# A change to a kernel

A Trainium2 kernel in raw Bass. Each change is traced through the code before it is run; then its result is given, and at the end why.

## The inputs

The reference program's inputs, by name, type and shape:

~~~text
L0_attn_x: float32 [2, 512, 256]
L0_attn_w_qkv: float32 [768, 256]
L0_attn_b_qkv: float32 [768]
L0_attn_w_out: float32 [256, 256]
L0_attn_b_out: float32 [256]
L0_ffn_router_w: float32 [8, 256]
L0_ffn_w1: float32 [8, 256, 128]
L0_ffn_w2: float32 [8, 256, 128]
L0_ffn_w3: float32 [8, 128, 256]
L1_attn_W_qkv: float32 [8192, 256]
L1_attn_W_z: float32 [4096, 256]
L1_attn_W_b: float32 [32, 256]
L1_attn_W_a: float32 [32, 256]
L1_attn_conv_w: float32 [8192, 1, 4]
L1_attn_dt_bias: float32 [32]
L1_attn_A_log: float32 [32]
L1_attn_norm_w: float32 [128]
L1_attn_W_out: float32 [256, 4096]
L1_ffn_Wsh_up: float32 [2, 256, 128]
L1_ffn_Wsh_down: float32 [2, 128, 256]
L1_ffn_Wrt_up: float32 [16, 256, 128]
L1_ffn_Wrt_down: float32 [16, 128, 256]
L1_ffn_W_router: float32 [256, 16]
~~~

## The kernel

This version passes the check below. Parts that the changes do not touch are left out, as marked.

~~~python
from contextlib import ExitStack
from itertools import islice
import numpy as np
import concourse.bass as bass
from concourse import mybir
F32 = mybir.dt.float32
BF16 = mybir.dt.bfloat16
F16 = mybir.dt.float16
F32R = mybir.dt.float32r
U32 = mybir.dt.uint32
ALU = mybir.AluOpType
ACT = mybir.ActivationFunctionType
AX = mybir.AxisListType
D = 256
NT = 8
C_ID, C_SEL, C_U, C_ONE, C_X1, C_Y1, C_LV = 0, 128, 256, 384, 512, 640, 768
LEVELS = range(2, 8)
C_IO = C_LV + 6 * 64
C_P = C_IO + 32
C_END = C_P + 1
HK = 16
NU = 4 * HK
RS = 1024.0
RCS = 2
TILES = 2 * 1024 // 128 + 15
GROUPS = (TILES + 3) // 4
def constants():
    i = np.arange(128)
    c = np.zeros((128, C_END), np.float32)
    c[:, C_ID:C_ID + 128] = np.eye(128)
    sel = c[:, C_SEL:C_SEL + 128]
    for h in range(4):
        sel[32 * h + 16, 32 * h:32 * h + 32] = 1.0
    c[:, C_U:C_U + 128] = i[:, None] <= i[None, :]
    c[:, C_ONE:C_ONE + 128] = 1.0
    def below(wd):
        bi, bj = i[:, None] // wd, i[None, :] // wd
        return np.eye(128) - 1.0 * ((bi == bj + 1) & (bj % 2 == 0))
    c[:, C_X1:C_X1 + 128] = below(1)
    c[:, C_Y1:C_Y1 + 128] = below(1).T
    for k in LEVELS:
        wd = 1 << (k - 1)
        c[:, C_LV + 64 * (k - 2):C_LV + 64 * (k - 1)] = below(wd)[:, i // wd % 2 == 0]
    c[:, C_IO:C_IO + 32] = np.arange(32)[None, :]
    c[:, C_P] = i
    return c
STEPS = [(b, g, j) for b in range(2) for g in range(4) for j in range(4)]
STEP = {x: n for n, x in enumerate(STEPS)}
PV_AT = {x: n + 1 for n, x in enumerate(x for x in STEPS if x[2] != 3)}
RANK = {
    "KS": {"ACT": -7.24, "DVE": -21.14, "PE": -0.36}, "KT": {"ACT": 0.02, "PE": -0.35},
    "U": {"ACT": 0.72, "PE": -2.96}, "Vt": {"ACT": -0.19, "PE": 0.11}, "Zt": {"ACT": 0.32, "DVE": 0.16, "PE": 0.59},
    "a": {"DVE": -3.59, "PE": -2.69}, "am": {"POOL": -7.81}, "b": {"ACT": -6.15, "PE": -3.95},
    "c": {"DVE": -0.24, "PE": -0.22}, "cc": {"POOL": -7.94}, "ck": {"ACT": -0.1, "DVE": 0.81, "PE": -1.14},
    "cq": {"ACT": 1.61, "DVE": -0.68, "PE": 1.48}, "crow": {"ACT": -17.3, "PE": -12.1, "SP": -21.48},
    "cum": {"PE": 3.92}, "cv": {"ACT": -2.95, "DVE": 1.64, "PE": 0.02}, "dec": {"ACT": 0.38, "POOL": 12.8},
    "dn": {"DVE": 0.03, "PE": 0.41}, "exd": {"DVE": -3.22, "PE": 0.05}, "exg": {"ACT": -3.8, "PE": -0.25},
    "exv": {"DVE": 1.69, "PE": -0.43}, "fWK": {"POOL": 14.16, "SP": 7.99}, "fWO": {"POOL": 13.63, "SP": 28.89},
    "fWV": {"POOL": 19.12, "SP": 23.09}, "fup": {"POOL": -1.62, "SP": 9.83}, "g0": {"ACT": 4.69},
    "gg": {"DVE": -1.21, "PE": 2.98}, "gram": {"DVE": 1.15, "PE": -0.02}, "gt": {"ACT": -2.48, "PE": 1.13},
    "kn": {"ACT": -0.17, "PE": -1.84, "POOL": 0.51}, "kns": {"ACT": 1.91},
    "ln1": {"ACT": -3.71, "DVE": -7.0, "PE": -9.09}, "max": {"SP": -2.34}, "mk": {"POOL": 2.59}, "nr2": {"DVE": 3.66},
    "nrm": {"DVE": 4.17, "POOL": 2.19}, "oc": {"ACT": -1.54}, "on": {"DVE": 2.5}, "op": {"DVE": 4.17, "PE": 2.53},
    "ot": {"ACT": -10.65, "PE": -6.88}, "ov": {"DVE": -1.85, "PE": 1.43}, "p1": {"DVE": -5.38, "PE": -0.5},
    "pl": {"POOL": -3.6}, "pre": {"ACT": -7.18, "DVE": -0.46}, "pt": {"DVE": -1.74}, "pv": {"PE": 1.9},
    "py": {"POOL": 7.65}, "r": {"DVE": -1.22, "PE": -2.82}, "row": {"SP": 15.41}, "rt": {"DVE": 2.98, "PE": -3.2},
    "rt1": {"DVE": -24.85, "PE": -16.16}, "sc": {"ACT": -0.6, "PE": 0.46}, "so": {"DVE": -1.97, "PE": -8.04},
    "spg": {"POOL": 0.49}, "sq": {"ACT": 2.09, "POOL": 11.04}, "stack": {"SP": -6.05},
    "tn": {"DVE": -1.95, "PE": -4.37}, "tn0": {"DVE": -3.02}, "top": {"ACT": 1.01, "DVE": -12.71},
    "tp": {"ACT": -4.63, "DVE": 0.32}, "up": {"ACT": 1.21, "PE": 0.22}, "w": {"DVE": 0.05, "PE": -1.58},
    "wab": {"PE": 2.1}, "x1": {"DVE": -10.34, "PE": -13.42}, "y": {"DVE": 2.41, "PE": 1.73},
}
class Part:
    def __init__(self, label, eng, cost, after, rank, takes):
        self.label, self.eng, self.cost, self.after, self.rank, self.takes = label, eng, cost, after, rank, takes
        self.gives, self.left, self.due = None, len(after), 0.0
class Plan:
    GRAIN = 0.140
    DELAY = {"PE": 0.22, "DVE": 0.1, "ACT": 0.12, "POOL": 0.15, "SP": 0.1, "DMA": 0.1}
    def __init__(self):
        self.parts = {}
    def add(self, label, rank, *parts, takes=False, gives=None):
        before = []
        for n, (eng, cost, *after) in enumerate(parts):
            after = set(before + [a for a in after if a])
            p = self.parts[label, eng] = Part(label, eng, cost, after,
                                              rank + RANK.get(label[0], {}).get(eng, 0.0), int(takes) if n == 0 else 0)
            before = [(label, eng)]
        p.gives = gives
    def arrange(self):
        then = {}
        for p in self.parts.values():
            for a in p.after:
                then.setdefault(a, []).append(p)
        idle = dict.fromkeys(self.DELAY, 0.0)
        bank_at, spare, held = [0.0] * 8, list(range(8)), {}
        def place(p):
            if p.takes == 2:
                return min(((max(bank_at[b], bank_at[b + 1]), b) for b in spare if b % 2 == 0 and b + 1 in spare),
                           default=None)
            return min(((bank_at[b], b) for b in spare), default=None)
        order, banks = {e: [] for e in idle}, []
        ready = [p for p in self.parts.values() if not p.left]
        while ready:
            first = None
            for p in ready:
                at = max(idle[p.eng], p.due)
                if p.takes:
                    if not place(p):
                        continue
# ... lines 111 to 140 left out
        rank = -100 + 2 * k
# ... lines 142 to 167 left out
        part, no, rank = (4 - j) / 4, 4 * b + g, -190 + 80 * b + n % 16
# ... lines 169 to 209 left out
def ready(b):
    return [(("ln1", 4 * b + 3), "DVE"), (("pv", 1, 3, 3), "PE")]
def plan_prologue(P):
    for b in range(2):
        P.add(("gt", b), -9, ("PE", 1.48, *ready(b), (("spg",), "POOL")), ("ACT", 0.6), takes=True, gives=("gt", b))
        P.add(("gg", b), -9, ("PE", 0.44, (("gt", b), "ACT")), ("DVE", 0.45), takes=True, gives=("gg", b))
    both = [(("gg", b), "DVE") for b in range(2)]
    P.add(("rt1",), -9, ("DVE", 0.2, *both))
    P.add(("pre", 1), -9, ("ACT", 1.9, *both), ("DVE", 1.6))
    P.add(("pre", 2), -9, ("ACT", 3.6, (("pre", 1), "DVE")), ("DVE", 1.0))
    P.add(("pre", 3), -9, ("ACT", 1.7, (("pre", 2), "DVE")), ("DVE", 0.9))
    P.add(("cum",), -9, ("PE", 1.0, (("pre", 3), "DVE")), takes=True)
    P.add(("crow",), -9, ("PE", 0.44, (("pre", 3), "DVE")), ("ACT", 0.5), ("SP", 2.5), takes=True)
    P.parts[("crow",), "ACT"].gives = ("crow",)
    P.add(("pre", 4), -9, ("DVE", 1.6, (("cum",), "PE")), ("ACT", 3.0), gives=("cum",))
    P.add(("pre", 5), -9, ("DVE", 0.6, (("pre", 4), "ACT")))
    P.add(("top", 1), -4, ("DVE", 1.5, (("rt1",), "DVE")), ("ACT", 1.6))
    P.add(("top", 2), -4, ("DVE", 4.5, (("top", 1), "ACT")))
def plan_keys(P, h):
    old = (("y", 4 * (h - 3) + 3), "PE") if h > 2 else None
    rank = [4 * h - 6 + 0.4 * k for k in range(11)]
    for k, (what, b) in enumerate((("ck", 0), ("ck", 1), ("cq", 0), ("cq", 1))):
        to = old if what == "cq" else (("kn", h - 1, b), "PE") if h else None
        x = what, h, b
        P.add(x, rank[k], ("PE", 1.48, (("fWK", h), "POOL"), *(ready(b) if h < 3 else ())), ("ACT", 0.69, to), ("DVE", 2.25),
              takes=True, gives=x)
    for b in range(2):
        P.add(("kn", h, b), rank[4 + 2 * b], ("PE", 0.44, (("ck", h, b), "DVE")), ("ACT", 2.0),
              ("POOL", 1.25, (("kns", h - 1, b), "ACT") if h else None), takes=True)
        P.add(("kns", h, b), rank[5 + 2 * b], ("ACT", 1.5, (("kn", h, b), "POOL"), old), gives=("kn", h, b))
    for b in range(2):
        P.add(("KT", h, b), rank[8 + b], ("PE", 0.44, (("kns", h, b), "ACT")), ("ACT", 0.6, old), takes=True,
              gives=("KT", h, b))
def plan_values(P, h):
    rank = [4 * h - 2 + k / 3 for k in range(12)]
    wv = ("fWV", h), "POOL"
    for k in range(4):
        v, b = divmod(k, 2)
        x = "cv", h, v, b
        P.add(x, rank[k], ("PE", 1.48, wv, *(ready(b) if h < 2 else ())), ("ACT", 0.69, (("Vt", h - 1, b, 1), "PE") if h else None), ("DVE", 2.25),
              takes=True, gives=x)
    for q in range(2):
        for b in range(2):
            x = "Vt", h, b, q
            to = (("KS", 4 * (h - 1) + 2 * q + 1, b), "DVE") if h else None
            P.add(x, rank[4 + 4 * q + b], ("PE", 0.44, (("cv", h, 0, b), "DVE"), (("cv", h, 1, b), "DVE")),
                  ("ACT", 0.6, to), takes=True, gives=x)
        for b in range(2):
            x = "Zt", h, 4 * b + 2 * q
            to = (("on", 4 * (h - 1) + 2 * q + 1), "DVE") if h else None
            P.add(x, rank[6 + 4 * q + b], ("PE", 1.49, wv, *(ready(b) if h < 2 else ())), ("ACT", 0.6, to), ("DVE", 0.69), takes=True, gives=x)
def plan_fetches(P, h):
    P.add(("fWK", h + 2), 4 * h, ("SP", 3.0, (("cq", h, 0), "PE"), (("cq", h, 1), "PE")), ("POOL", 1.9))
    values = [(("cv", h, v, b), "PE") for v in range(2) for b in range(2)] + [(("Zt", h, n), "PE") for n in (0, 2, 4, 6)]
    P.add(("fWV", h + 2), 4 * h, ("SP", 4.5, *values), ("POOL", 3.8))
    P.add(("fWO", h + 2), 4 * h, ("SP", 3.0, (("y", 4 * h + 3), "PE")), ("POOL", 0.7))
def plan_inverse(P, u):
    h, rank = u // 4, u - 2
    def earlier(n, what, eng, *at):
        return ((what, u - n, *at), eng) if u >= n else None
    P.add(("row", u), rank - 1, ("SP", 2.5, (("crow",), "SP"), earlier(RCS, "dec", "ACT")))
# ... lines 271 to 295 left out
    (h, i), rank = divmod(u, 4), u + 0.5
# ... lines 297 to 319 left out
def plan_expert(P, e):
    for b in range(2):
        rank = -2 + (2 * e + b) * 0.5
        to = (("dn", *divmod(2 * e + b - 1, 2), 1), "PE") if e + b else None
        P.add(("up", e, b), rank, ("PE", 1.48, (("fup", e), "POOL"), (("ln1", NT - 1), "DVE")), ("ACT", 3.16, to), takes=True,
              gives=("up", e, b))
        for q in range(2):
            x = "dn", e, b, q
            P.add(x, rank + 0.3, ("PE", 0.86, (("up", e, b), "ACT")), ("DVE", 0.96, (("dn", e - 1, b, q), "DVE") if e else None),
                  takes=True, gives=x)
# ... lines 330 to 335 left out
        rank = 1 + 5.5 * g
# ... lines 337 to 345 left out
        P.add(("su", g), rank + 0.2, ("PE", 1.85, (("sT", g), "ACT"), *[(("sw", t), "DMA") for t in tiles]),
              ("ACT", 3.16, *old), takes=True, gives=("su", g))
# ... lines 348 to 350 left out
    rank = 1 + 5.5 * GROUPS
# ... lines 352 to 360 left out
def order1():
    P = Plan()
# ... lines 363 to 379 left out
NTH = {}
# ... lines 381 to 387 left out
    def __init__(self):
        self.n, self.place, self.prior = [0] * 8, {}, {}
        self.freed = [None] * 8
    def put(self, key, *banks):
        b = banks[0]
        self.n[b] += 1
        self.place[key] = b, self.n[b]
        self.prior[key] = [self.freed[x] for x in banks if self.freed[x]]
        for x in banks:
            self.freed[x] = b, self.n[b]
class Turns:
    def __init__(self, *banks):
        self.banks, self.n = banks, 0
    def next(self):
        self.n += 1
        return self.banks[(self.n - 1) % len(self.banks)]
def place_products():
    B = Banks()
# ... lines 406 to 416 left out
BANKS = place_products()
class Lane:
    def __init__(self, eng):
        self.eng, self.past = eng, {}
    def wait_ge(self, sem, value):
        if self.past.get(sem.name, 0) < value:
            self.past[sem.name] = value
            self.eng.wait_ge(sem, value)
def tiles_of(g):
    return min(4, TILES - 4 * g)
def cols(u):
    h, i = u // 4, u % 4
    return [(32 * (4 * b + i) + 2 * h + v) for b in range(2) for v in range(2)]
def build(nc, A, out):
    with ExitStack() as ctx:
        def sem(name):
            return ctx.enter_context(nc.semaphore(name))
        def sb(name, shape, dt=F32, scope=None):
            return (scope or ctx).enter_context(nc.sbuf_tensor(name, shape, dt))
        ps = ctx.enter_context(nc.psum_tensor("ps", [128, 8, 512], F32))
        s_full = [sem("s_full%d" % b) for b in range(8)]
        s_free = [sem("s_free%d" % b) for b in range(8)]
        def full(*key):
            b, n = BANKS.place[key]
            return s_full[b], n
        def done(*key):
            b, n = BANKS.place[key]
            return s_free[b], n
        def bank(*key):
            return BANKS.place[key][0]
        def room(*key):
            return [(s_free[b], n) for b, n in BANKS.prior[key]]
        def twins(first, second, shape):
            here = ExitStack()
            a = sb(first, shape, scope=here)
            here.close()
            return a, sb(second, shape, F32R)
# ... lines 454 to 459 left out
        XL = sb("XL", [128, 2, 1024], F32R)
        st = sb("st", [128, NT, D])
        facc = sb("facc", [128, NT, D])
        small = sb("small", [128, 640])
# ... lines 464 to 469 left out
        wab, wabl = twins("wab", "wabl", [128, 2, 80])
# ... lines 471 to 473 left out
        cb = sb("cb", [128, 2, 128], BF16)
# ... lines 475 to 479 left out
        sc = ExitStack()
# ... lines 481 to 483 left out
        QS = sb("QS", [128, 8, 1024], F32R, scope=sc)
        KS = sb("KS", [128, 8, 1024], F32R, scope=sc)
        Mp = sb("Mp", [128, NT, 32], scope=sc)
        MT = sb("MT", [32, 1024], F32R, scope=sc)
        MX = sb("MX", [128, 2, 4, 16], F32R, scope=sc)
# ... lines 489 to 496 left out
        CH = sb("CH", [128, 4, 1024], F32R, scope=sa)
        CL = sb("CL", [128, 4, 1024], F32R, scope=sa)
# ... lines 499 to 501 left out
        OT = sb("OT", [128, 2, 512], scope=sc)
        rB = sb("rB", [128, 2, 512], scope=sc)
        sc.close()
        spread = nc.dram_tensor("spread", (2, 512, 1024), F32, kind="Internal").ap()
        rowmax = nc.dram_tensor("rowmax", (2, 32, 512), F32, kind="Internal").ap()
        crow = nc.dram_tensor("crow", (256, 128), F32, kind="Internal").ap()
        x1d = nc.dram_tensor("x1d", (1024, D), F32, kind="Internal").ap()
        rows_in = nc.dram_tensor("rows_in", (128 * TILES, D), F32, kind="Internal").ap()
        rows_out = nc.dram_tensor("rows_out", (128 * TILES, D), F32, kind="Internal").ap()
        dec = sb("dec", [128, 8, 256])
        beta, logd, cum, Dt, Dp, DC, bE, cumb = (dec[:, k, :] for k in range(8))
# ... lines 513 to 515 left out
        WO = sb("WO", [128, 2, 2, D])
        QC = sb("QC", [128, 3, 1024])
        yk = sb("yk", [128, 1024])
        yv = sb("yv", [128, 2, 1024])
        KT = sb("KT", [128, 3, NT, 128])
        KN = sb("KN", [128, 3, NT, 128])
        V = sb("V1", [128, NT, 256])
        Z = sb("Z", [128, NT, 256])
        E = sb("E", [128, 4, 129])
        PT = sb("PT1", [128, 4, 4, 128])
        M = sb("M", [128, 2, 4, 128])
        MH = sb("MHi", [128, 2, 4, 128], F16)
        LT = sb("LT", [128, 3, 4, 128], F16)
        ML = sb("ML", [128, 3, 4, 128], F16)
        XY = sb("XY", [128, 3, 2, 512], F16)
        ZL = sb("ZL", [128, 6, 4, 128], F16)
        R = sb("R", [128, 4, 128], F16)
        C = sb("C", [128, 4, 128], F16)
        W = sb("W", [128, 2, 4, 128])
        idk = sb("idk", [128, 128])
        id16 = sb("id16", [128, 128], F16)
        RC = sb("RC", [128, RCS, 4, 128])
        S = sb("S", [128, 2, 2, 128])
        RH = sb("RH", [128, 2, 2, 128])
        De = sb("De", [128, 2, 2, 128])
        D2 = sb("D2", [128, 2, 2, 128])
        O = sb("O", [128, 2, 4, 128])
        QO = sb("QSc", [128, 4, 128])
        OGT = sb("OGT", [128, 4, 128])
        sq = sb("sq", [128, 2, 128])
# ... lines 546 to 548 left out
        up, upl = twins("up", "upl", [128, 2, 2, 128])
# ... lines 550 to 555 left out
        XS = st[:, 4:8, :].rearrange("p n d -> p (n d)").rearrange("p (c t) -> p c t", c=2)
# ... lines 557 to 559 left out
        GT = O[:].rearrange("p a l t -> p (a l t)")[0:80, :]
        GA = PT[:].rearrange("p a l t -> p (a l t)")[:, 0:640].rearrange("p (n e) -> p n e", n=NT)
        ss, rn = small[:, 512:520], small[:, 520:528]
        mh = small[:, 536:544]
        so, ro = (small[:, a:a + 8].rearrange("p (s l) -> p s l", s=2) for a in (544, 552))
        idb = ident.unsqueeze(1).broadcast_to((128, 4, 128))
        def spread4(a):
            return a.unsqueeze(1).broadcast_to((128, 4, a.shape[1]))
        def xy(u, k):
            return XY[:, u % 3, k, :].rearrange("p (l t) -> p l t", l=4)
        def half(a, k, odd):
            wd = 1 << (k - 1)
            blocks = "p l (n o t) -> p l n o t" if len(a.shape) == 3 else "p (n o t) -> p n o t"
            a = a.rearrange(blocks, o=2, t=wd)
            return a[:, :, :, odd, :] if len(a.shape) == 5 else a[:, :, odd, :]
        def changed(u, k):
            wd, a = 1 << (k - 1), XY[:, u % 3]
            return bass.AP(a.tensor, a.offset, [a.ap[0], [512 + wd, 2], [2 * wd, 256 // wd], [1, wd]])
        def lv(k):
            wd = 1 << (k - 1)
            m = cst[:, C_LV + 64 * (k - 2):C_LV + 64 * (k - 1)]
            return spread4(m).rearrange("p l (n t) -> p l n t", t=wd)
        def q4(b):
            return ps[:, b, :].rearrange("p (l t) -> p l t", l=4)
        def wide(a, n):
            return a.unsqueeze(2).broadcast_to((128, NT, n))
# ... lines 586 to 615 left out
        TOP = (12,)
# ... lines 617 to 620 left out
        s_raw, s_tap, s_sqk, s_rk, s_rn, s_th, s_wo = (sem(n) for n in (
            "s_raw", "s_tap", "s_sqk", "s_rk", "s_rn", "s_th", "s_wo"))
# ... lines 623 to 625 left out
        def chunked(a):
            return a.rearrange("(c p) n -> p c n", p=128)
        def nth(eng, *x):
            return NTH[eng, x]
        def conv_tile(x):
            kind, h = x[:2]
            b = x[-1]
            at = slice(512 * b, 512 * b + 512)
            if kind == "ck":
                return WKh, WKl, s_sWK, 128, 1, yk[:, at]
            if kind == "cq":
                return WKh, WKl, s_sWK, 0, 0, QC[:, h % 3, at]
            v = x[2]
            return WVh, WVl, s_sWV, 128 * v, 2 + v, yv[:, v, at]
# ... lines 640 to 674 left out
            def fetch(dst, name, h, sems):
                sp.dma_start(dst[:, h % 2], chunked(A[name][h])).then_inc(sems[h % 2], 16)
            def fetch_up(e):
                sp.dma_start(up[:, e % 2], chunked(A["up"][e])).then_inc(d_up[e % 2], 16)
                sp.dma_start(dn_w[:, e % 2], A["down"][e]).then_inc(d_up[e % 2], 16)
# ... lines 680 to 761 left out
        def run_tensor(pe):
            w = Lane(pe)
            def enter(*key):
                for s, n in room(*key):
                    w.wait_ge(s, n)
                return bank(*key)
            def turn(layer, n):
                bk = enter("ln%d" % layer, n)
                w.wait_ge(s_xn[layer], n + 1)
                for c in range(2):
                    m = pe.transpose(ps[:, bk, 128 * c:128 * c + 128], st[:, n, 128 * c:128 * c + 128], ident)
                signal(m, "ln%d" % layer, n)
            def signal(m, *key):
                m.then_inc(full(*key)[0], 1)
            def three(o, wh, wl, xh, xl, c, turned=False):
                for k, (a, b) in enumerate(((wh, xh), (wh, xl), (wl, xh))):
                    if turned:
                        a, b = b, a
                    m = pe.matmul(o, a, b, start=c + k == 0, stop=c == 1 and k == 2)
                return m
            def gate_logits(key, wt, E_):
                bk = enter(*key)
                for n in range(NT):
                    for c in range(2):
                        m = pe.matmul(ps[:, bk, E_ * n:E_ * n + E_], xnT[:, c, 128 * n:128 * n + 128], wt[:, c, :],
                                      start=c == 0, stop=c == 1)
                signal(m, *key)
# ... lines 789 to 808 left out
            for x in ORDER1["PE"]:
# ... lines 810 to 834 left out
                elif what == "p1":
                    b, g, i = x[1:]
                    L = 128 * (i + 1)
# ... lines 838 to 1154 left out
        def run_vector(dve):
            w = Lane(dve)
            def leave(m, *key):
                m.then_inc(done(*key)[0], 1)
            def scaled(layer, n):
                dve.scalar_tensor_tensor(out=st[:, n, :], in0=xt[:, n, :], scalar=mv[:, 2 * n:2 * n + 1],
                                         in1=rs[:, n:n + 1].broadcast_to((128, D)), op0=ALU.subtract,
                                         op1=ALU.mult).then_inc(s_xn[layer], 1)
            def take_logits(key, lg, E_):
                w.wait_ge(*full(*key))
                leave(dve.tensor_copy(lg, ps[:, bank(*key), 0:NT * E_].rearrange("p (n e) -> p n e", e=E_)), *key)
                w.wait_ge(*done(*key))
            def weights_of_logits(lg, E_):
                st_ = s_top[1]
                for n in range(NT):
                    m = dve.max(mx8[:, n, :], lg[:, n, :])
                m.then_inc(st_, 1)
                w.wait_ge(st_, 1)
                dve.tensor_tensor(lg, lg, mx8[:, :, 0:1].broadcast_to((128, NT, E_)), ALU.subtract).then_inc(st_, 1)
            def best_two(layer, lg, c):
                st_ = s_top[layer]
                for n in range(NT):
                    m = dve.max(mx8[:, n, :], lg[:, n, :])
                m.then_inc(st_, 1)
                w.wait_ge(st_, c + 1)
                for n in range(NT):
                    m = dve.max_index(ix8[:, n, :], mx8[:, n, :], lg[:, n, :])
                m.then_inc(st_, 1)
                w.wait_ge(st_, c + 2)
                dve.tensor_copy(top_i, ix8[:, :, 0:2]).then_inc(st_, 1)
# ... lines 1185 to 1198 left out
            def softmax_of_two():
                st_ = s_top[0]
                w.wait_ge(s_topx[0], 1)
                dve.tensor_scalar(top_r, top_d, 1.0, None, ALU.add).then_inc(st_, 1)
                w.wait_ge(st_, 5)
                dve.reciprocal(top_w[:, :, 0], top_r).then_inc(st_, 1)
                w.wait_ge(st_, 6)
                dve.tensor_tensor(top_w[:, :, 1], top_d, top_w[:, :, 0], ALU.mult).then_inc(st_, 1)
# ... lines 1207 to 1286 left out
            def v3(a):
                return a.rearrange("p (n h) -> p n h", n=NT)
            def by_row(a):
                return a.unsqueeze(1).broadcast_to((128, NT, 32))
            for x in ORDER1["DVE"]:
# ... lines 1292 to 1454 left out
                elif what == "dn":
                    e, b, q = x[1:]
                    w.wait_ge(*full(*x))
                    if e:
                        w.wait_ge(*done("dn", e - 1, b, q))
                    for k in range(2):
                        n = 4 * b + 2 * q + k
# ... lines 1462 to 1475 left out
                elif what == "cb":
                    n = x[1]
                    w.wait_ge(d_cb[n % 4], 32 * (n // 4 + 1))
                    w.wait_ge(*done("dn", 1, n // 4, n % 4 // 2))
                    for k in range(2):
                        w.wait_ge(s_cb, 2 * n + k)
# ... lines 1482 to 1494 left out
                elif what in ("gram", "pt"):
                    u = x[1]
                    g4 = ps[:, bank("gram", u), :].rearrange("p (b k t) -> p b k t", b=2, k=2)
                    def both(k):
                        return g4[:, :, k, :].unsqueeze(2).broadcast_to((128, 2, 2, 128))
                    def v22(a):
                        return a.rearrange("p (b v) t -> p b v t", b=2)
                    w.wait_ge(*full("gram", u))
                    w.wait_ge(s_E, nth("ACT", "dec", u))
                    if what == "gram":
                        if u > 1:
                            w.wait_ge(s_ml, nth("POOL", "py", u - 2))
                        dve.tensor_tensor(v22(M[:, u % 2]), both(0), v22(E[:, :, 0:128]), ALU.mult).then_inc(s_m, 1)
                    else:
                        if u > 3:
                            w.wait_ge(*full("so", u - 4, 0))
                            w.wait_ge(*full("so", u - 4, 1))
                        leave(dve.tensor_tensor(v22(PT[:, u % 4]), both(1), v22(E[:, :, 1:129]), ALU.mult), "gram", u)
                elif what == "x1":
# ... lines 1514 to 1548 left out
                elif what == "KS":
# ... lines 1550 to 1554 left out
                    w.wait_ge(*full("U", u - 1, b))
                    w.wait_ge(*done("Vt", h, b, i // 2))
                    for v in range(2):
                        cl = cc[2 * b + v]
# ... lines 1559 to 1562 left out
                elif what == "so":
# ... lines 1564 to 1566 left out
                    if u:
                        w.wait_ge(*done("so", u - 1, b))
                    if u > 1:
                        w.wait_ge(*full("ot", u - 2))
                    else:
                        w.wait_ge(s_pos, 13)
# ... lines 1573 to 1580 left out
                    if i:
                        w.wait_ge(*done("KS", u, b))
                        m = dve.tensor_tensor(o, ob, QO[:, 2 * b:2 * b + 2, :], ALU.add)
                    else:
                        m = dve.tensor_copy(o, ob)
                    leave(m, *x)
                elif what == "on":
                    u = x[1]
                    h, i = u // 4, u % 4
                    w.wait_ge(s_ro, nth("POOL", "sq", u))
                    for b in range(2):
                        w.wait_ge(*done("Zt", h, (4 * b + i) // 2 * 2))
                    for l in range(4):
                        b, v = l // 2, l % 2
# ... lines 1595 to 1608 left out
        def run_scalar(act):
            w = Lane(act)
            def leave(m, *key):
                m.then_inc(done(*key)[0], 1)
            def take_turned(n):
                w.wait_ge(*full("ln0", n))
                leave(act.activation(xnT[:, :, 128 * n:128 * n + 128],
                                     ps[:, bank("ln0", n), 0:256].rearrange("p (c t) -> p c t", c=2), ACT.Copy),
                      "ln0", n)
# ... lines 1618 to 1627 left out
            def v3(a):
                return a.rearrange("p (n h) -> p n h", n=NT)
            for x in ORDER1["ACT"]:
# ... lines 1631 to 1634 left out
                elif what == "exg":
# ... lines 1636 to 1638 left out
                    if k > 2:
                        for q in range(2):
                            w.wait_ge(*full("exd", *divmod(k - 3, 2), q))
                    leave(act.activation(hT0[:, k % 3, :], ps[:, bank(*x), :], ACT.Silu), *x)
                elif what == "g0":
                    for n in range(4 * x[1], 4 * x[1] + 4):
                        w.wait_ge(*done("exd", 7, n // 4, n % 4 // 2))
                        act.activation(facc[:, n, :], facc[:, n, :], ACT.Silu).then_inc(s_g0, 1)
                elif what == "sc":
# ... lines 1648 to 1650 left out
                    if n > 2:
                        before = STEPS[n - 3]
                        if before[2] == 3:
                            w.wait_ge(*full("pv", *before[:2], 0))
                        else:
                            w.wait_ge(s_pv, PV_AT[before])
# ... lines 1657 to 1659 left out
                elif what == "oc":
                    b, g = x[1:]
                    w.wait_ge(*full("pv", b, g, 0))
                    if 4 * b + g > 1:
                        w.wait_ge(s_aT, 4 * b + g - 1)
# ... lines 1665 to 1678 left out
                elif x == ("pre", 1):
                    w.wait_ge(*done("gg", 0))
                    w.wait_ge(*done("gg", 1))
                    act.activation(v3(beta), GA[:, :, 16:48], ACT.Exp, scale=-1.0).then_inc(s_da, 1)
                elif x == ("pre", 2):
# ... lines 1684 to 1689 left out
                elif x == ("pre", 3):
                    w.wait_ge(s_dd, 5)
                    act.activation(Dt, Dt, ACT.Ln).then_inc(s_da, 1)
                elif x == ("pre", 4):
                    w.wait_ge(s_dd, 11)
                    bk = bank("cum")
                    act.activation(Dt, ps[:, bk, 0:256], ACT.Exp)
                    leave(act.activation(DC, ps[:, bk, 256:512], ACT.Exp), "cum")
                    act.activation(Dp, Dp, ACT.Exp).then_inc(s_da, 1)
                    act.activation(bE, bE, ACT.Exp).then_inc(s_da, 1)
                elif what in ("ck", "cq", "cv"):
                    h, b = x[1], x[-1]
                    *_, j, dst = conv_tile(x)
                    w.wait_ge(*full(*x))
                    if what == "ck" and h:
                        w.wait_ge(*full("kn", h - 1, b))
                    elif what == "cq" and h > 2:
                        w.wait_ge(*full("y", 4 * (h - 3) + 3))
                    elif what == "cv" and h:
                        w.wait_ge(*full("Vt", h - 1, b, 1))
                    act.activation(dst, ps[:, bank(*x), :], ACT.Copy, scale=cw[:, h, j, 3:4]).then_inc(s_raw, 1)
                elif what == "kn":
                    h, b = x[1:]
                    w.wait_ge(*full(*x))
                    for i in range(4):
                        w.wait_ge(s_sqk, 4 * nth("ACT", *x) - 4 + i)
                        act.activation(sq[:, 0, :], ps[:, bank(*x), 128 * i:128 * i + 128], ACT.Square,
                                       accum_out=ss[:, 4 * b + i:4 * b + i + 1]).then_inc(s_sqk, 1)
                elif what == "kns":
                    h, b = x[1:]
                    w.wait_ge(s_rn, nth("POOL", "kn", h, b))
                    if h > 2:
                        w.wait_ge(*full("y", 4 * (h - 3) + 3))
                    for i in range(4):
                        n = 4 * b + i
                        m = act.activation(KN[:, h % 3, n, :], ps[:, bank("kn", h, b), 128 * i:128 * i + 128], ACT.Copy,
                                           scale=rn[:, n:n + 1])
                    leave(m, "kn", h, b)
                elif what == "KT":
                    h, b = x[1:]
                    w.wait_ge(*full(*x))
                    if h > 2:
                        w.wait_ge(*full("y", 4 * (h - 3) + 3))
                    leave(act.activation(KT[:, h % 3, 4 * b:4 * b + 4, :], q4(bank(*x)), ACT.Copy), *x)
                elif what == "Vt":
                    h, b, q = x[1:]
                    w.wait_ge(*full(*x))
                    if h:
                        w.wait_ge(*full("U", 4 * (h - 1), b))
                        w.wait_ge(s_rh, nth("DVE", "KS", 4 * (h - 1) + 2 * q + 1, b))
                    n = 4 * b + 2 * q
                    leave(act.activation(V[:, n:n + 2, :], ps[:, bank(*x), :].rearrange("p (k t) -> p k t", k=2),
                                         ACT.Copy), *x)
                elif what == "Zt":
                    h, n = x[1:]
                    w.wait_ge(*full(*x))
                    if h:
                        w.wait_ge(s_on, nth("DVE", "on", 4 * (h - 1) + n % 4 + 1))
                    act.activation(Z[:, n:n + 2, :], ps[:, bank(*x), :].rearrange("p (k t) -> p k t", k=2),
                                   ACT.Tanh, scale=0.5).then_inc(s_th, 1)
                elif what == "up":
                    e, b = x[1:]
                    w.wait_ge(*full(*x))
                    if e + b:
                        w.wait_ge(*full("dn", *divmod(2 * e + b - 1, 2), 0))
                        w.wait_ge(*full("dn", *divmod(2 * e + b - 1, 2), 1))
                    leave(act.activation(hT[:], ps[:, bank(*x), :], ACT.Gelu), *x)
                elif what == "crow":
                    w.wait_ge(*full("crow"))
                    leave(act.activation(RC[:, RCS - 1, 0:2, :].rearrange("p k t -> p (k t)"),
                                         ps[:, bank("crow"), 0:256], ACT.Copy), "crow")
                elif what == "dec":
                    u = x[1]
                    w.wait_ge(s_const, 1)
                    w.wait_ge(s_lag, nth("POOL", "dec", u))
                    if u:
                        w.wait_ge(*done("gram", u - 1))
                    act.activation(E[:, :, 1:129], RC[:, u % RCS], ACT.Exp).then_inc(s_E, 1)
                elif what == "b":
# ... lines 1769 to 1772 left out
                elif what == "KS":
                    u, b = x[1:]
                    cc, bk = cols(u), bank(*x)
                    w.wait_ge(s_rh, nth("DVE", *x))
                    w.wait_ge(*done("so", u - 1, b))
                    for v in range(2):
                        cl = cc[2 * b + v]
# ... lines 1780 to 1782 left out
                elif what == "U":
# ... lines 1784 to 1786 left out
                    if u:
                        w.wait_ge(*full("so", u - 1, b))
                    for v in range(2):
                        cl = cc[2 * b + v]
# ... lines 1791 to 1794 left out
                elif what == "sq":
                    u = x[1]
                    w.wait_ge(*done("so", u, 0))
                    w.wait_ge(*done("so", u, 1))
                    if u > 1:
                        w.wait_ge(s_r0, nth("POOL", "sq", u - 2))
                    for l in range(4):
                        w.wait_ge(s_sqo, 4 * nth("ACT", *x) - 4 + l)
                        act.activation(sq[:, 1, :], O[:, u % 2, l, :], ACT.Square,
                                       accum_out=so[:, u % 2, l:l + 1]).then_inc(s_sqo, 1)
                elif what == "ot":
                    u = x[1]
# ... lines 1807 to 1810 left out
                elif what == "sT":
                    g = x[1]
                    w.wait_ge(*full(*x))
                    if g:
                        w.wait_ge(*full("su", g - 1))
                    n = 128 * tiles_of(g)
                    leave(act.activation(XS[:, :, 0:n], ps[:, bank(*x):bank(*x) + 2, 0:n], ACT.Copy), *x)
                elif what == "su":
                    g = x[1]
                    w.wait_ge(*full(*x))
                    for q in range(2):
                        if g:
                            w.wait_ge(*full("sd", g - 1, q))
                        else:
                            w.wait_ge(*full("dn", 1, 1, q))
                    n = 128 * tiles_of(g)
                    leave(act.activation(hT[:, 0:n], ps[:, bank(*x), 0:n], ACT.Gelu), *x)
# ... lines 1828 to 1831 left out
        def run_gpsimd(pool):
            w = Lane(pool)
            for p0 in (32, 96):
                pool.memset(KS[p0:p0 + 32].bitcast(F32), 1.0).then_inc(s_ones, 1)
                pool.memset(QS[p0:p0 + 32].bitcast(F32), 0.0).then_inc(s_ones, 1)
            w.wait_ge(s_ones, 4)
# ... lines 1838 to 1844 left out
            def split(raw, hi, lo, s_hi, s_lo, n):
                pool.tensor_copy(hi, raw).then_inc(s_hi, 1)
                w.wait_ge(s_hi, n)
                pool.tensor_tensor(lo, raw, hi.bitcast(F32), ALU.subtract).then_inc(s_lo, 1)
            def split_WK(h):
                w.wait_ge(d_WK[h % 2], 16 * (h // 2 + 1))
                split(WK[:, h % 2], WKh[:, h % 2], WKl[:, h % 2], s_hWK, s_sWK, h + 1)
            def split_WV(h):
                w.wait_ge(d_WV[h % 2], 16 * (h // 2 + 1))
                split(WV[:, h % 2], WVh[:, h % 2], WVl[:, h % 2], s_hWV, s_sWV, h + 1)
            def split_up(e):
                w.wait_ge(d_up[e % 2], 32 * (e // 2 + 1))
                split(up[:, e % 2], uph[:, e % 2], upl[:, e % 2], s_hup, s_sup, e + 1)
            def scale_wo(h):
                wt = WO[:, h % 2].rearrange("p c n -> p (c n)")
                w.wait_ge(d_l1, 64)
                w.wait_ge(d_WO[h % 2], 16 * (h // 2 + 1))
                pool.tensor_scalar(wt, wt, nwc[:, 0:1], 0.5, ALU.mult, ALU.mult).then_inc(s_wo, 1)
            for x in ORDER1["POOL"]:
# ... lines 1864 to 1866 left out
                elif x[0] == "mk":
                    j, n = x[3], STEP[x[1:]]
                    diag = PT0[:, n % 3, :, 128 * j:128 * j + 128]
                    w.wait_ge(*done("sc", *x[1:], 0))
                    w.wait_ge(*done("sc", *x[1:], 1))
                    pool.affine_select(out=diag, in_=diag, compare_op=ALU.is_ge, fill=0.0, base=0,
                                       pattern=[[0, 4], [1, 128]], channel_multiplier=-1).then_inc(s_mask, 1)
                elif x[0] == "am":
                    b, g = x[1:]
                    w.wait_ge(*done("ov", b, g))
                    pool.tensor_tensor(aT[:, g, 512 * b:512 * b + 512], OT[:, g % 2, :], rB[:, g % 2, :],
                                       ALU.mult).then_inc(s_aT, 1)
# ... lines 1879 to 1894 left out
                elif x == ("cc", 3):
                    for n in range(NT):
                        w.wait_ge(*full("ln1", n))
                    w.wait_ge(d_xs, 16)
                    pool.memset(yacc[:], 0.0).then_inc(s_y0, 1)
# ... lines 1900 to 1906 left out
                elif x[0] == "sw":
# ... lines 1908 to 1910 left out
                    if g:
                        w.wait_ge(*full("sd", g - 1, k // 2))
                    else:
                        for e in range(2):
                            for b in range(2):
                                for q in range(2):
                                    w.wait_ge(*full("dn", e, b, q))
                        w.wait_ge(s_dd, 13)
                        w.wait_ge(*done("crow"))
                        w.wait_ge(*done("cum"))
                    pool.indirect_dma_start(wtile[k], None, A["ud"], bass.IndirectOffsetOnAxis(ap=rowi[:, t:t + 1], axis=0)
                                            ).then_inc(d_wt[k], 16)
                elif x[0] == "cb":
# ... lines 1924 to 1927 left out
                    else:
                        for q in range(2):
                            w.wait_ge(*full("sd", GROUPS - 1, q))
                    for k in range(2):
                        pool.indirect_dma_start(wtile[n % 4][:, 256 * k:256 * k + 256], None, rows_out,
                                                bass.IndirectOffsetOnAxis(ap=posi[:, k, n:n + 1], axis=0)).then_inc(d_cb[n % 4], 16)
                elif x[0] == "kn":
# ... lines 1935 to 1938 left out
                    if h:
                        w.wait_ge(*done("kn", h - 1, b))
                    pool.tensor_tensor(rb, ss[:, 4 * b:4 * b + 4], mh[:, 0:4], ALU.pow).then_inc(s_rk, 1)
                    w.wait_ge(s_rk, at)
                    pool.tensor_scalar(rb, rb, 1e12, None, ALU.min).then_inc(s_rn, 1)
                elif x[0] == "dec":
                    u = x[1]
# ... lines 1946 to 1955 left out
                elif x[0] == "pl":
                    u = x[1]
                    w.wait_ge(s_m, nth("DVE", "gram", u))
                    if u > 1:
                        w.wait_ge(s_ml, nth("POOL", "py", u - 2))
                    if u > 2:
                        w.wait_ge(*full("r", u - 3))
# ... lines 1963 to 1992 left out
        def _(eng):
            run_sync(eng)
        @block.tensor
        def _(eng):
            run_tensor(eng)
        @block.vector
        def _(eng):
            run_vector(eng)
        @block.scalar
        def _(eng):
            run_scalar(eng)
        @block.gpsimd
        def _(eng):
            run_gpsimd(eng)
def lay_out(I):
    f = np.float32
    I = {k: np.asarray(v) for k, v in I.items()}
    a = {"cst": constants(), "x": I["L0_attn_x"].reshape(1024, D)}
    w, b = I["L0_attn_w_qkv"], I["L0_attn_b_qkv"]
    def slots(part, one):
        wp = np.zeros((D, 16, 32), f)
        wp[:, :, :16] = w[256 * part:256 * part + 256].T.reshape(D, 16, 16)
        bp = np.zeros((16, 32), f)
        bp[:, :16] = b[256 * part:256 * part + 256].reshape(16, 16)
        if one:
            bp[:, 16] = 1.0
        return wp.reshape(D, 512), bp.reshape(512)
# ... lines 2020 to 2035 left out
    up = I["L1_ffn_Wrt_up"]
# ... lines 2037 to 2050 left out
def kernel(**inputs):
    import concourse.bacc as _bacc
    from concourse.bass_utils import run_bass_kernel_spmd as _run
    nc = _bacc.Bacc("TRN2", target_bir_lowering=False, num_devices=1, dynamic_dma_scratch_size=1024)
    arrays = lay_out(inputs)
    A = {k: nc.dram_tensor("in_" + k, a.shape, mybir.dt.from_np(a.dtype), kind="ExternalInput").ap()
         for k, a in arrays.items()}
    out = nc.dram_tensor("out_0", (1024, D), F32, kind="ExternalOutput").ap()
    build(nc, A, out)
    r = _run(nc, [{"in_" + k: a for k, a in arrays.items()}], core_ids=[0])
    return np.asarray(r.results[0]["out_0"]).reshape(2, 512, D)
~~~

## The check

Each version is built for the chip and then run in the instruction-level simulator with its race detector on. The run must end, and the outputs must be finite and agree with the reference within bounds. A version can fail by a data race, a semaphore race, a deadlock, NaN or inf, wrong values, a read of memory that it has not written, or a refusal by the build. The simulator fills memory that was never written with NaN and refuses most reads of bytes that still belong to an earlier tile.

## Change 1, to the kernel above

~~~diff
--- before.py
+++ after.py
@@ -76,6 +76,7 @@
         self.gives, self.left, self.due = None, len(after), 0.0
 class Plan:
     GRAIN = 0.140
+    SCALE = {"DVE": 0.94}
     DELAY = {"PE": 0.22, "DVE": 0.1, "ACT": 0.12, "POOL": 0.15, "SP": 0.1, "DMA": 0.1}
     def __init__(self):
         self.parts = {}
@@ -83,7 +84,7 @@
         before = []
         for n, (eng, cost, *after) in enumerate(parts):
             after = set(before + [a for a in after if a])
-            p = self.parts[label, eng] = Part(label, eng, cost, after,
+            p = self.parts[label, eng] = Part(label, eng, cost * self.SCALE.get(eng, 1.0), after,
                                               rank + RANK.get(label[0], {}).get(eng, 0.0), int(takes) if n == 0 else 0)
             before = [(label, eng)]
         p.gives = gives
~~~

### Trace

1. Hunk one adds a class constant `SCALE = {"DVE": 0.94}` to `Plan`. Hunk two changes the `cost` given to each `Part` from `cost` to `cost * self.SCALE.get(eng, 1.0)`. No buffer, bank, semaphore or shape is named in either hunk. What moves is the modelled cost of DVE parts, hence possibly the order of parts per engine and the bank given to each product.

2. Legality in Python. `SCALE` is a class attribute read through `self`, and `add` is a method of `Plan`. `eng` takes the values "PE", "DVE", "ACT", "POOL", "SP", "DMA"; `.get(eng, 1.0)` covers those absent. Costs are floats: `("DVE", 2.25)` becomes 2.115, and `("PE", 1.48, ...)` stays 1.48. Nothing raises.

3. What does cost reach? In the printed part of `arrange`, `at = max(idle[p.eng], p.due)` uses times that costs advance. The rest of `arrange` is left out, so the new order cannot be computed. The dependency sets `after` do not depend on cost, and a part becomes ready only when `p.left` reaches 0. Any order produced is therefore a topological order of the same graph.

4. Do bank waits follow a new order? `place` picks from `spare`, by smallest `bank_at`. `Banks.put` records `self.place[key] = b, self.n[b]` and `self.prior[key]` from `freed`. `enter` waits on `room(*key)`, and `full`/`done` look the pair up by key. For bank 3 with two holders, the first gets (3, 1) and the second (3, 2) with prior [(3, 1)]. A swap changes both pairs consistently. `place_products` is partly left out, but the accessors are keyed.

5. Is a free count safe if the order of holders changes? The second holder's matmul waits for `s_free[b] >= n`, and the first holder's last reader does the increment. Holders of a bank thus form a chain, and both semaphores rise in chain order. For two-bank products, `prior` lists both banks and `freed[x] = b, n` points to the first bank's counter, which is consistent.

6. Are shared counters computed from the order? `s_rn` uses `nth("POOL", "kn", h, b)`, `s_rh` uses `nth("DVE", ...)`, `s_E` uses `nth("ACT", "dec", u)`, `s_sqk` uses `4 * nth("ACT", *x) - 4 + i`. `NTH` is indexed by engine and part, so it is evidently a rank; its filling is left out. These move with the order.

7. Which waits use fixed numbers? `w.wait_ge(s_on, nth("DVE", "on", ...))` follows. `s_hWK`/`s_sWK` use `h + 1`: does POOL process fWK in order of h? `("fWK", h + 2)` depends on `cq` of h, whose PE part depends on `("fWK", h)`, so only same-parity heads are chained directly. The `ck` ACT part of h needs `kn` of h - 1 on PE, but the PE part of `ck` h does not. Ranks `4 * h` separate the heads, and the POOL cost is unscaled, so a swap by a 6% DVE change is unlikely.

8. `s_dd` thresholds 5, 11, 13 and `s_topx`: `pre` 1, 2, 3 are chained through ACT and DVE, `pre` 4 follows `cum`, and `pre` 5 follows `pre` 4. `rt1` and `top` use other counters (`s_lg`, `s_top`). The order of `s_dd` increments is held by edges. `s_m` uses `nth("DVE", "gram", u)`.

9. `s_pv` uses `PV_AT[before]`, a number fixed by STEPS order; `s_aT` uses `4 * b + g - 1`; `s_cb` uses `2 * n + k`; `s_xn` uses `n + 1`. These need PE `pv`, POOL `am`, DVE `cb` and DVE `nr2` parts in index order. The edges for softmax and rows are left out (`plan_softmax0`, `plan_rows0`). The rank formula `-190 + 80 * b + n % 16` is printed and steps by 1 within a batch. Could DVE `nr2` parts swap when DVE is cheaper? All DVE costs shrink alike, and equal-kind parts keep their relative ranks; no printed line shows a swap.

10. Buffer reuse guarded by program order rather than by semaphore: does one exist on a reordered pair? In ACT `dec`, `RC[:, u % RCS]` is written after `earlier(RCS, "dec", "ACT")`, an edge. ACT `E` write waits `done("gram", u - 1)`, but the DVE read by `gram` of M also ends before `pt` only if `gram` precedes `pt`; `leave` sits on `pt`. DVE starts in queue order and the increment fires on completion of a later FIFO operation, provided the edge gram→pt stands; that edge is in left-out lines and does not depend on cost.

11. Deadlock: does each emitted wait have a matching edge in the plan? ACT `up` waits both `dn` q = 0 and q = 1, with `to` naming q = 1 only. PE `dn` q = 0 before q = 1 rests on equal rank and insertion order; both wait for the same `up` ACT part, so DVE scaling acts only through bank availability. If q = 1 were placed first, q = 0 could follow ACT `up`, but that wait still needs only PE work not waiting on that `up`. A cycle would need `dn` q = 0 to stand in PE's queue behind work that waits, directly or not, on that `up`.

12. The residual risk is an edge missing from the plan that the former order hid. The cost tables appear hand-tuned and ranks perturbed per engine, which suggests that the emitter tolerates new orders. The riskiest place is the set of fixed counters in steps 7 and 9; rank spacing and the `ORDER1`-keyed accessors `full`, `done`, `nth` cover what is printed. The forecast is a pass with a different schedule.

Verdict before the run: it passes the check (chance of passing: 80 in 100).

### Result

The version failed with a data race.

~~~text
RaceCondition: Single-core race (core 0)
WRITE(small) without proper synchronization with prior op READ(small) which is Pool instruction #79, but this WRITE is only synchronized with Pool instructions through #63.
Prior Instruction I-23141 :  PL TensorTensor wait:S[s_sqk]>=4 out=[dt.float32@small_set+520:[[640, 128], [1, 4]]] in=[dt.float32@small_set+512:[[640, 128], [1, 4]], dt.float32@small_set+536:[[640, 128], [1, 4]]] op=AluOpType.pow  update:S[s_rk]++1
Current Instruction I-19218 : ACT Activation wait:S[s_sqk]>=4 out=[dt.float32@sq_set:[[256, 128], [1, 128]], dt.float32@small_set+512:[[640, 128], [1, 1]]] in=[dt.float32@ps_set+1024:[[4096, 128], [1, 128]], 0, 1, 0] func=ActivationFunctionType.Square  update:S[s_sqk]++1
~~~

## Trying a fix

Pool #79 is the `ALU.pow` of `kn`. It reads `small+512` to 515, the `b = 0` half of `ss`. The current ACT `Square` writes `small+512`, so it has `b = 0`, `i = 0`. Its wait `s_sqk>=4` equals `4 * nth - 4`, so it is the second ACT `kn`, of a later head, likely 1. It waits only for its product and for earlier squares. What protected `ss` was an earlier ACT `kns(h - 1, b)`, which waits on `s_rn`, signalled after `pow`. `plan_keys` puts that predecessor on the POOL part of `kn` only. The new `cost * self.SCALE.get(eng, 1.0)` therefore let ACT `kn` overtake `kns`. A repair can order `kns(h - 1, b)` before ACT `kn(h, b)`; a bare wait would leave the planner unaware of the order.

~~~diff
--- before.py
+++ after.py
@@ -236,5 +236,6 @@
               takes=True, gives=x)
     for b in range(2):
-        P.add(("kn", h, b), rank[4 + 2 * b], ("PE", 0.44, (("ck", h, b), "DVE")), ("ACT", 2.0),
+        P.add(("kn", h, b), rank[4 + 2 * b], ("PE", 0.44, (("ck", h, b), "DVE")),
+              ("ACT", 2.0, (("kns", h - 1, b), "ACT") if h else None),
               ("POOL", 1.25, (("kns", h - 1, b), "ACT") if h else None), takes=True)
         P.add(("kns", h, b), rank[5 + 2 * b], ("ACT", 1.5, (("kn", h, b), "POOL"), old), gives=("kn", h, b))
~~~

With the edge, ACT emits `kns(h - 1, b)` first, and its `s_rn` wait covers the `pow` before any square overwrites `ss`. The POOL part already had this predecessor, so the edge adds no cycle and makes no bank release depend on anything new. No semaphore count or buffer changes. The main risk is another order, hidden behind this first race or created by the rearranged plan, that a left-out line fails to guard. Chance of passing: 72 in 100.

The patched version passed the check.

The run confirms that the added edge removes the reported race and exposes no second fault in that plan; the patched version was not run on a chip. It cures the fault with more order than needed: only the `pow` must precede the squares, yet they now follow all of `kns`, so ACT can no longer take the squares between the `pow` and `kns`. "No semaphore count or buffer changes" is too strong: `nth` thresholds may move with the order. That `kns` protected `ss` before is likely; the former order is not printed.

## Why change 1 failed

A program that reuses a scratch across engines must order the new writer after the old reader; a wait on the writer's own counter orders the writer only with itself. The rule is the race message's. The Trainium skill's architecture page also calls unsynchronised access by independent engines a real hazard, so a chip could take a wrong norm (not run). Before the change, queue order behind `kns` likely protected these lines.

The trace in hindsight. Step 10 asked the right question, whether reuse was guarded only by program order, then tested just `RC`, `E` and `M` and never `ss`. It also misread two of these: ACT `dec` reads `RC` (the edge it quotes belongs to the SP `row` part), and DVE `gram` reads `E` and writes `M`. Step 6 quoted `4 * nth("ACT", *x) - 4 + i` and checked that the number moves with the order, not what it orders. Step 3 was right that any order respects the graph, but not every order that the buffers need was in the graph. The printed `("ACT", 2.0)` of `kn` had neither Pool `kn` nor ACT `kns` of the previous head before it; the patched version adds the latter. Pool's `done("kn", h - 1, b)` guards `rn`, not `ss`.

Step 12 named a missing edge hidden by the former order, then dismissed it because the tables look hand-tuned; that shows nothing about tolerance of new orders. It also ranked fixed counters as riskiest, and the run did not fail there.

To carry over. When a change can reorder generated per-engine queues, check for each buffer that is written again that the writer is ordered after the other engine's previous reader. A wait on the writer's own counter alone does not do that. A part earlier in the writer's queue can be relied on for it only if that part waits for the reader and a path of edges in the plan keeps it ahead.
